# A change to a kernel

A Trainium2 kernel in raw Bass. Each change is traced through the code before it is run; then its result is given, and at the end why.

## The inputs

From the reference program:

~~~python
kernel_name = 'mk_seq_postln_d1_jaxref_r8_88e634'
~~~

The reference program's inputs, by name, type and shape:

~~~text
L0_attn_hidden_states: float32 [4, 512, 256]
L0_attn_Wq: float32 [256, 256]
L0_attn_Wk: float32 [256, 256]
L0_attn_Wv: float32 [256, 256]
L0_attn_Wb: float32 [256, 8]
L0_attn_conv_q: float32 [256, 4]
L0_attn_conv_k: float32 [256, 4]
L0_attn_conv_v: float32 [256, 4]
L0_attn_norm_w: float32 [32]
L0_attn_Wo: float32 [256, 256]
L0_ffn_Wr: float32 [256, 8]
L0_ffn_Wg: float32 [8, 256, 176]
L0_ffn_Wu: float32 [8, 256, 176]
L0_ffn_Wd: float32 [8, 176, 256]
~~~

## The kernel

This version passes the check below. Parts that the changes do not touch are left out, as marked.

~~~python
from contextlib import ExitStack
import concourse.bass as bass
from concourse import mybir
F32 = mybir.dt.float32
F32R = mybir.dt.float32r
F16 = mybir.dt.float16
I32 = mybir.dt.int32
ALU = mybir.AluOpType
ACT = mybir.ActivationFunctionType
AX = mybir.AxisListType
P = 128
B, T, D = 4, 512, 256
H, DH, TAPS = 8, 32, 4
HG, HL = 2, 4
C = 32
NC = T // C
G = HG * NC
KT = D // P
TT = T // P
E, I, TOP = 8, 176, 2
F = E * I
# ... lines 22 to 32 stand in the diff
    return ap.rearrange("p (g i) -> p g i", i=C)
def along(ap, n):
    return ap.unsqueeze(2).broadcast_to((ap.shape[0], ap.shape[1], n))
def build(nc, x, wq, wk, wv, wb, cq, ck, cv, norm_w, wo, wr, wg, wu, wd, out):
    ctx = ExitStack()
    FIRST, LAST = 0, B - 1
    def sb(name, shape, dt=F32):
        return ctx.enter_context(nc.sbuf_tensor(name, shape, dt))
    def sem(name):
        return ctx.enter_context(nc.semaphore(name))
    with ctx:
        w_hi, w_lo = (sb(f"w_{s}", [P, KT, 3, D], F32R) for s in ("hi", "lo"))
        wb_hi, wb_lo = (sb(f"wb_{s}", [P, KT, P], F32R) for s in ("hi", "lo"))
# ... lines 46 to 49 left out
        taps = sb("taps", [P, 3, HG, TAPS])
        norm_col = sb("norm_col", [P, 1])
        ident = sb("ident", [P, P])
        eye = sb("eye", [P, C])
        causal = sb("causal", [P, C])
        before = sb("before", [P, E, E])
        xT_hi, xT_lo = (sb(f"xT_{s}", [P, KT, T], F32R) for s in ("hi", "lo"))
        y = sb("y", [P, 3, HG * T])
        tok = sb("tok", [P, 3, G * C])
        big = sb("big", [P, 2 * G * C])
        bd1, bd2 = (sb(f"bd{j}", [P, 2, G, HL, C], F16) for j in (1, 2))
        halves = [sb(f"halves{j}", [P, 2, G * C], F16) for j in range(2)]
        R_h = sb("R_h", [P, 2, G, 2 * C], F16)
        zb = sb("zb", [P, G * C])
        R = sb("R", [P, G, 2 * C])
# ... lines 65 to 74 stand in the diff
        cw = sb("cw", [P, TT, E])
        sg = sb("sg", [P, 2, I])
# ... lines 77 to 80 left out
        ri2 = sb("ri2", [P, TT], I32)
        xin = y[:, 0, :].rearrange("p (t n) -> p t n", t=TT)
# ... lines 83 to 103 stand in the diff
        of_hi, of_lo = (w[:].rearrange("p k t -> p (k t)") for w in (xT_hi, xT_lo))
        yout = x2
# ... lines 106 to 118 left out
        def loaded(j):
            return 16 * sum(2 if i < E else 1 for i in range(j % 2, j + 1, 2))
        BETWEEN = [range(0, 2), range(2, 6), range(6, 10), range(10, 14)]
# ... lines 122 to 127 stand in the diff
            if e in table and 0 <= t - table[e][0] < TT:
                return t - table[e][0], table[e][1]
            return None
        pa = ctx.enter_context(nc.psum_tensor("pa", [P, 4, BANK], F32))
        pg = [ctx.enter_context(nc.psum_tensor(f"pg{i}", [P, BANK], F32)) for i in range(2)]
        ph = ctx.enter_context(nc.psum_tensor("ph", [P, BANK], F32))
        py = ctx.enter_context(nc.psum_tensor("py", [P, BANK], F32))
        paf = pa[:].rearrange("p r n -> p (r n)")
        pa64 = paf.rearrange("p (g n) -> p g n", n=2 * C)
        names = """ld_x ld_res ld_small ld_w ld_slot0 ld_slot1 st_out
# ... lines 138 to 143 left out
            bdP_done inv_done mul_done TT_done bdT_done mm2_done wu_done mm4_done m_done n_done
            mm3_done qe_done pu_done mt_done bdM_done qet_done bdQe_done s_done rec_done o_ready
# ... lines 146 to 153 stand in the diff
                    step(n)
# ... lines 155 to 157 left out
        def _(sp):
            def load_x(b):
                if b is not FIRST:
                    sp.wait_ge(s["rs_done"], b)
# ... lines 162 to 168 stand in the diff
            def store(b):
                sp.wait_ge(s["out_ok"], (b + 1))
                sp.dma_start(out[bass.ds(b, 1), :, :].rearrange("o (t p) n -> p (o t) n", p=P), yout[:]).then_inc(s["st_out"], 16)
# ... lines 172 to 205 left out
        def _(pe):
            def three(dst, a_hi, a_lo, b_hi, b_lo, first, last):
                pe.matmul(dst, a_hi, b_hi, start=first, stop=False)
                pe.matmul(dst, a_hi, b_lo, start=False, stop=False)
                return pe.matmul(dst, a_lo, b_hi, start=False, stop=last)
            def three16(dst, bd, g, high, low):
                b_hi, b_lo = (bd[:, part, g, :, :].rearrange("p h i -> p (h i)") for part in range(2))
                pe.matmul(dst, b_hi, high, start=True, stop=False)
                pe.matmul(dst, b_hi, low, start=False, stop=False)
# ... lines 215 to 254 stand in the diff
                pe.wait_ge(s["bdT_done"], b + 1)
                pe.wait_ge(s["bdT_low"], b + 1)
                for r in range(4):
                    for g in range(8 * r, 8 * r + 8):
                        last = three16(pa64[:, g, :], bd1, g, R_h[:, 0, g, :], R_h[:, 1, g, :])
# ... lines 260 to 269 left out
                for r in range(4):
                    pe.wait_ge(s["m_done"], 4 * b + r + 1)
                    pe.wait_ge(s["n_done"], 4 * b + r + 1)
# ... lines 273 to 281 stand in the diff
                    pe.wait_ge(s["s_done"], (NC - 1) * b + c)
                    for hg in range(HG):
# ... lines 284 to 291 stand in the diff
                for hg in range(HG):
                    for c in range(NC):
                        last = three16(pa[:, 2 + hg, c * C:(c + 1) * C], bd2, hg * NC + c, S_h[:, 0, hg, c, :], S_h[:, 1, hg, c, :])
                    last.then_inc(s["o_ready"], 1)
# ... lines 296 to 332 left out
            def experts(m, n):
                t, e = divmod(n, E)
                if t < TT:
                    if n >= 2:
                        pe.wait_ge(s["h_done"], TT * E * m + n - 1)
                    for k in range(KT):
                        a, c = (w[:, k, t * P:(t + 1) * P] for w in (x2T_hi, x2T_lo))
                        last = three(pg[e % 2][:, 0:2 * I], a, c, gu_hi[:, k, e, :], gu_lo[:, k, e, :], k == 0, k == KT - 1)
                    last.then_inc(s["gu_ready"], 1)
                if due(TRANSPOSE_AT, n):
                    transposes(m, *due(TRANSPOSE_AT, n))
# ... lines 344 to 371 stand in the diff
            def spread(dst, src, done):
                for q in range(HL):
                    rows = slice(q * C, q * C + C)
                    last = act.activation(dst[rows, 0, :, q, :], blocks(src[rows, 0, :]), ACT.Copy)
                last.then_inc(done, 1)
            def high(b, src, k, done):
# ... lines 378 to 388 stand in the diff
                for j in range(3):
# ... lines 390 to 404 stand in the diff
            def spread_k(b):
# ... lines 406 to 415 stand in the diff
                act.wait_ge(s["A_done"], b + 1)
                act.activation(blocks(pt), pa64[:, :, C:2 * C], ACT.Copy).then_inc(s["pt_done"], 1)
# ... lines 418 to 427 stand in the diff
                for r in range(4):
                    act.wait_ge(s["m_done"], 4 * b + r + 1)
                    act.activation(Nst[:, 8 * r:8 * r + 8, :], pa64[:, 8 * r:8 * r + 8, C:2 * C], ACT.Copy).then_inc(s["n_done"], 1)
# ... lines 431 to 434 left out
                spread(bd1, halves[0], s["bdM_done"])
# ... lines 436 to 441 stand in the diff
            def normalise_o(b):
                act.wait_ge(s["otok_done"], HG * (b + 1))
                act.activation(sqo, otok, ACT.Square).then_inc(s["sqo_done"], 1)
            def take_of(b):
                act.wait_ge(s["of_done"], b + 1)
                act.activation(of_hi, of, ACT.Copy).then_inc(s["of_hi_done"], 1)
            def x2_split(b):
                if b is not FIRST:
                    act.wait_ge(s["gu_ready"], TT * E * b)
# ... lines 451 to 456 stand in the diff
                t, e = divmod(n, E)
# ... lines 458 to 473 left out
            def high_parts(part):
                for j in BETWEEN[part]:
# ... lines 476 to 524 stand in the diff
            def low_starts(b):
                low(b, knf, 0, s["K_hi"], s["K_lo"])
                pool.wait_ge(s["rhs_hi"], b + 1)
                pool.tensor_tensor(rhs_h[1], rhs1, rhs_h[0], ALU.subtract).then_inc(s["rhs_lo"], 1)
                low(b, kn, 1, s["Kt_hi"], s["Kt_lo"])
                pool.wait_ge(s["R_hi"], b + 1)
                pool.tensor_tensor(R_h[:, 1, :, :], R[:], R_h[:, 0, :, :], ALU.subtract).then_inc(s["R_lo"], 1)
# ... lines 532 to 535 left out
            def low_later(b):
                low(b, TTr, 0, s["T_hi"], s["T_lo"])
# ... lines 538 to 545 stand in the diff
            def settled(ins):
                own[0] += 1
                ins.then_inc(s["pool_a"], 1)
# ... lines 549 to 556 left out
            pool.affine_select(out=before[:], in_=before[:], compare_op=ALU.is_gt, fill=0.0, base=0, pattern=[[1, E], [-1, E]], channel_multiplier=0).then_inc(s["const_ok"], 1)
            def low_parts(part):
                for j in BETWEEN[part]:
# ... lines 560 to 577 stand in the diff
                body(b, True)
            body(B - 1, False)
        @block.vector
        def _(dve):
            class Own:
                def __init__(self, semaphore, per_batch):
                    self.sem, self.per, self.n, self.b = semaphore, per_batch, 0, 0
                def begin(self, b, n=0):
                    self.b, self.n = b, n
                def __call__(self, ins):
                    self.n += 1
                    ins.then_inc(self.sem, 1)
                    return self.n
# ... lines 591 to 597 stand in the diff
                guess = i.bitcast(F32)
                for step in range(3):
                    o.wait()
                    o(dve.scalar_tensor_tensor(t, guess, -0.5, guess, ALU.mult, ALU.mult))
# ... lines 602 to 608 stand in the diff
                o(dve.tensor_tensor(m[:, :, 0], st[:, :, 1], st[:, :, 4], ALU.add))
# ... lines 610 to 618 left out
            def spread_low(b, dst, k, before, done):
                dve.wait_ge(before, b + 1)
                for q in range(HL):
                    rows = slice(q * C, q * C + C)
                    last = dve.tensor_copy(dst[rows, 1, :, q, :], blocks(halves[k][rows, 1, :]))
                last.then_inc(done, 1)
            def x_split(b):
# ... lines 626 to 677 stand in the diff
                return prod[:, at:at + rows * size * size].rearrange("p (i c j) -> p i c j", c=size, j=size)
# ... lines 679 to 684 stand in the diff
                own(dve.tensor_copy(X[:, C::2 * C + 2], A[:, C::2 * C + 2]))
                size = 2
                while size < C:
                    pairs = C // (2 * size)
# ... lines 689 to 709 left out
                    size *= 2
# ... lines 711 to 718 stand in the diff
                    dve.tensor_tensor(WU_h[:, 1, gs, :], pa64[:, gs, :], WU_h[:, 0, gs, :], ALU.subtract).then_inc(s["wl_done"], 1)
                for r in range(4):
                    dve.wait_ge(s["mm4_done"], 4 * b + r + 1)
                    gs = slice(8 * r, 8 * r + 8)
                    dve.tensor_tensor(blocks(Mx)[:, gs, :], pa64[:, gs, 0:C], eye[:].unsqueeze(1).broadcast_to((P, 8, C)), ALU.add).then_inc(s["m_done"], 1)
# ... lines 724 to 730 stand in the diff
                    dve.tensor_tensor(blocks(Qe)[:, gs, :], pa64[:, gs, 0:C], blocks(qn)[:, gs, :], ALU.add).then_inc(s["qe_done"], 1)
# ... lines 732 to 737 stand in the diff
                own.wait()
                for c in range(NC - 1):
# ... lines 740 to 742 left out
                    else:
                        dve.wait_ge(s["rec_done"], (NC - 2) * b + c)
                        at = (c % 2) * HG * C
                        product = pa[:, 0, at:at + HG * C].rearrange("p (r n) -> p r n", r=HG)
                        own(dve.tensor_tensor(S_h[:, 0, :, c + 1, :], product, N4[:, :, c, :], ALU.add))
# ... lines 748 to 768 stand in the diff
            def layer_norm(b):
# ... lines 770 to 784 left out
                own.wait()
                moments(own, stats, mv, so[:, 0:TT])
                rsqrt(own, so[:, 0:TT], io[:, 0:TT], to[:, 0:TT], ro[:, 0:TT])
# ... lines 788 to 797 stand in the diff
                own(dve.tensor_reduce(row[:, 0, :], logits, AX.X, ALU.max))
                own.wait()
                dve.tensor_tensor(lg[:], logits, row[:, 0, :].unsqueeze(2).broadcast_to(k3), ALU.subtract).then_inc(s["lm_done"], 1)
# ... lines 801 to 818 left out
                own.wait()
                own(dve.tensor_reduce(row[:, 1, :], rank[:], AX.X, ALU.add))
                own.wait()
# ... lines 822 to 832 stand in the diff
                        dve.wait_ge(s["hT_ready"], NHT * (TT * m + t - 1) + min(((e + 1) * I - 1) // (4 * P) + 1, NHT))
                    dve.wait_ge(s["silu2_done"], TT * E * m + n + 1)
                    dve.scalar_tensor_tensor(h[:, e * I:(e + 1) * I], pg[e % 2][:, I:2 * I], cw[:, t, e:e + 1], sg[:, e % 2, :], ALU.mult, ALU.mult).then_inc(s["h_done"], 1)
# ... lines 836 to 882 left out
            dve.tensor_tensor(wo_lo[:], stage_o, wide(wo_hi[:]), ALU.subtract)
# ... lines 884 to 899 stand in the diff
                        step(n)
# ... lines 901 to 930 stand in the diff
def kernel(**inputs):
# ... lines 932 to 943 left out
~~~

## The check

Each version is built for the chip and then run in the instruction-level simulator with its race detector on. The run must end, and the outputs must be finite and agree with the reference within bounds. A version can fail by a data race, a semaphore race, a deadlock, NaN or inf, wrong values, a read of memory that it has not written, or a refusal by the build. The simulator fills memory that was never written with NaN and refuses most reads of bytes that still belong to an earlier tile.

## Change 1, to the kernel above

~~~diff
--- before.py
+++ after.py
@@ -22,11 +22,12 @@
 FT = F // P
 BANK = 512
 L2_EPS, RMS_EPS, LN_EPS = 1e-6, 1e-5, 1e-5
+V_FLOOR = 1e-6
 MAGIC = float(0x5F3759DF)
 HT_CHUNKS = [(0, 4), (4, 8), (8, FT)]
 NHT = len(HT_CHUNKS)
 STEPS = TT * E + 4
-DVE_PREPARE, DVE_MIX, DVE_EXPERTS = 28, 147, 25
+DVE_PREPARE, DVE_MIX, DVE_EXPERTS = 14, 153, 25
 def wide(ap):
     return ap.bitcast(F32)
 def blocks(ap):
@@ -65,10 +66,10 @@
         A = sb("A", [P, C * C])
         X = sb("X", [P, C * C])
         beta, nbeta, th = sb("beta", [P, G]), sb("nbeta", [P, G]), sb("th", [P, G])
-        ss, rs, rt = sb("ss", [P, 2 * G]), sb("rs", [P, 2 * G]), sb("rt", [P, 2 * G])
-        ri = sb("ri", [P, 2 * G], I32)
-        so, ro, to = sb("so", [P, G]), sb("ro", [P, G]), sb("to", [P, G])
-        io = sb("io", [P, G], I32)
+        ss, rs, rt = (sb(n, [P, 3 * G + HG]) for n in ("ss", "rs", "rt"))
+        ri = sb("ri", [P, 3 * G + HG], I32)
+        v_sum, v_beta, o_eps = sb("v_sum", [P, HG]), sb("v_beta", [P, G]), sb("o_eps", [P, HG])
+        v_row, v_all = th, sb("v_all", [P, 1])
         x2 = sb("x2", [P, TT, D])
         stats, mv = sb("stats", [P, TT, 6]), sb("mv", [P, TT, 2])
         x2T_hi, x2T_lo = (sb(f"x2T_{s}", [P, KT, T], F32R) for s in ("hi", "lo"))
@@ -83,21 +84,24 @@
         sq = y[:].rearrange("p j n -> p (j n)")
         btr = y[:, 2, 0:T]
         xres = y[:, 2, :].rearrange("p (t n) -> p t n", t=TT)
+        v_scale = rs[:, 2 * G:2 * G + HG]
+        so, ro, to, io = (a[:, 2 * G + HG:] for a in (ss, rs, rt, ri))
         kn, TTr, Mx, QeT = (tok[:, 0, :] for _ in range(4))
         qn, Qe = (tok[:, 1, :] for _ in range(2))
         knf, pt = (tok[:, 2, :] for _ in range(2))
         Mt, otok, of = (zb[:] for _ in range(3))
         Y = zb[:, 0:256]
-        pair, tie = (zb[:, j * TT * E * E:(j + 1) * TT * E * E].rearrange("p (t e f) -> p t e f", t=TT, e=E) for j in range(2))
+        scratch = y[:, 1, :]
+        pair, tie = (scratch[:, j * TT * E * E:(j + 1) * TT * E * E].rearrange("p (t e f) -> p t e f", t=TT, e=E) for j in range(2))
         rhs1 = big[:].rearrange("p (g n) -> p g n", n=2 * C)
         prod = big[:]
         wr_raw, wb_raw = (zb[:, j * KT * E:(j + 1) * KT * E].rearrange("p (k e) -> p k e", e=E) for j in range(2))
         S_new = zb[:, 0:HG * C].rearrange("p (r n) -> p r n", r=HG)
-        lg, pr, rank = (zb[:, 2 * TT * E * E + j * TT * E:2 * TT * E * E + (j + 1) * TT * E].rearrange("p (t e) -> p t e", e=E) for j in range(3))
-        row = zb[:, 2 * TT * E * E + 3 * TT * E:2 * TT * E * E + 3 * TT * E + 4 * TT].rearrange("p (j t) -> p j t", t=TT)
+        lg, pr, rank = (scratch[:, 2 * TT * E * E + j * TT * E:2 * TT * E * E + (j + 1) * TT * E].rearrange("p (t e) -> p t e", e=E) for j in range(3))
+        row = scratch[:, 2 * TT * E * E + 3 * TT * E:2 * TT * E * E + 3 * TT * E + 4 * TT].rearrange("p (j t) -> p j t", t=TT)
         Nst, PU = (big[:, j * G * C:(j + 1) * G * C].rearrange("p (g n) -> p g n", n=C) for j in range(2))
         on, sqo = big[:, 0:G * C], big[:, G * C:2 * G * C]
-        x1 = big[:, 0:TT * D].rearrange("p (t n) -> p t n", t=TT)
+        x1 = xres
         WU_h = R[:].rearrange("p g n -> p (g n)").bitcast(F16).rearrange("p (s g n) -> p s g n", s=2, n=2 * C)
         rhs_h = [a.bitcast(F16).rearrange("p (g n) -> p g n", n=2 * C) for a in (A[:], zb[:])]
         S_h = A[:].bitcast(F16).rearrange("p (s r c n) -> p s r c n", s=2, r=HG, c=NC)
@@ -122,6 +126,7 @@
         def earlier(b, k):
             return not isinstance(b, int) or b >= k
         TRANSPOSE_AT = {4: (0, 0), 7: (0, 1), 1: (1, 2)}
+        EARLY = 2
         DOWN_AT = {5: (0, 0), 0: (1, 1), 2: (1, 2)}
         def due(table, n):
             t, e = divmod(n, E)
@@ -146,8 +151,15 @@
             otok_done sqo_done ro_done on_done of_done of_hi_done of_lo_done wo_ready x1_done pm_done down_done x2_done
             x2T_ready x2T_hi_done x2T_lo_done lg_ready lm_done exp_done cw_done
             gu_ready silu2_done h_done hT_ready hT_hi_done hT_lo_done y1_done out_ok
-            dve_p dve_a dve_m pool_a""".split()
+            roots_done dve_0 dve_p dve_a dve_m pool_a""".split()
         s = {n: sem(n) for n in names}
+        PROJECT_AT = {1: 0, 2: 1, 3: 2, 4: 3, 5: 4, 6: 5, 8: 6}
+        BETA_AT = 2
+        CONVOLVE_AT = {3 + n: (2 * n, 2 * n + 1) for n in range(9)}
+        EXPERT_AT = {c: 22 + c - 8 for c in range(8, NC - 1)}
+        TAIL = 29
+        def bank_of(n):
+            return 1 + (n + 2) % 3
         def steps(step, first, last):
             if step:
                 for n in range(first, last):
@@ -162,7 +174,7 @@
                 sp.dma_start(xin[:], x[bass.ds(b, 1), :, :].rearrange("o (t p) n -> p (o t) n", p=P)).then_inc(s["ld_x"], 16)
             def load_res(b):
                 if b is not LAST:
-                    sp.wait_ge(s["tok_done"], 3 * (b + 2))
+                    sp.wait_ge(s["sq_done"], 3 * (b + 2))
                 else:
                     sp.wait_ge(s["x1_done"], b)
                 sp.dma_start(xres[:], x[bass.ds(b, 1), :, :].rearrange("o (t p) n -> p (o t) n", p=P)).then_inc(s["ld_res"], 16)
@@ -215,40 +227,35 @@
                 return pe.matmul(dst, b_lo, high, start=False, stop=True)
             def x_transposes(b):
                 pe.wait_ge(s["ld_x"], 16 * (b + 1))
-                if b is not FIRST:
-                    pe.wait_ge(s["proj_free"], 7 * b)
-                if earlier(b, 2):
-                    pe.wait_ge(s["cw_done"], b - 1)
                 for k in range(KT):
                     for t in range(TT):
-                        last = pe.transpose(pa[:, k, t * P:(t + 1) * P], xin[:, t, k * P:(k + 1) * P], ident[:])
+                        last = pe.transpose(pa[:, 1 + k, t * P:(t + 1) * P], xin[:, t, k * P:(k + 1) * P], ident[:])
                     last.then_inc(s["xT_ready"], 1)
-            def projections(b):
-                pe.wait_ge(s["xT_lo_done"], KT * (b + 1))
-                for n in range(7):
-                    if n >= 4:
-                        pe.wait_ge(s["proj_free"], 7 * b + n - 3)
-                    dst = pa[:, (n + 2) % 4, :]
-                    for k in range(KT):
-                        if n == 0:
-                            a, c = wb_hi[:, k, :], wb_lo[:, k, :]
-                        else:
-                            j, hg = divmod(n - 1, HG)
-                            a, c = (w[:, k, j, hg * P:(hg + 1) * P] for w in (w_hi, w_lo))
-                        last = three(dst, a, c, xT_hi[:, k, :], xT_lo[:, k, :], k == 0, k == KT - 1)
-                    last.then_inc(s["proj_ready"], 1)
+            def projection(b, n):
+                if n == 0:
+                    pe.wait_ge(s["xT_lo_done"], KT * (b + 1))
+                if n >= 3:
+                    pe.wait_ge(s["proj_free"], 7 * b + n - 2)
+                for k in range(KT):
+                    if n == 0:
+                        a, c = wb_hi[:, k, :], wb_lo[:, k, :]
+                    else:
+                        j, hg = divmod(n - 1, HG)
+                        a, c = (w[:, k, j, hg * P:(hg + 1) * P] for w in (w_hi, w_lo))
+                    last = three(pa[:, bank_of(n), :], a, c, xT_hi[:, k, :], xT_lo[:, k, :], k == 0, k == KT - 1)
+                last.then_inc(s["proj_ready"], 1)
             def gram(b):
-                if b is not LAST:
-                    pe.wait_ge(s["proj_free"], 7 * (b + 2))
+                if b is FIRST:
+                    pe.wait_ge(s["proj_free"], 7)
                 else:
-                    pe.wait_ge(s["cw_done"], b)
+                    pe.wait_ge(s["lm_done"], b)
                 pe.wait_ge(s["rhs_lo"], b + 1)
                 pe.wait_ge(s["bdK_done"], b + 1)
                 pe.wait_ge(s["bdK_low"], b + 1)
                 for g in range(G):
                     last = three16(pa64[:, g, :], bd1, g, rhs_h[0][:, g, :], rhs_h[1][:, g, :])
                 last.then_inc(s["mm1_done"], 1)
-            def solve(b):
+            def solve(b, step, prepares):
                 pe.wait_ge(s["R_lo"], b + 1)
                 pe.wait_ge(s["A_done"], b + 1)
                 pe.wait_ge(s["pt_done"], b + 1)
@@ -273,9 +280,12 @@
                     for g in range(8 * r, 8 * r + 8):
                         last = three16(pa64[:, g, :], bd2, g, WU_h[:, 0, g, :], WU_h[:, 1, g, :])
                     last.then_inc(s["mm3_done"], 1)
-            def recurrence(b, step):
+                steps(step, 20, 22)
                 pe.wait_ge(s["qe_done"], 4 * (b + 1))
                 pe.wait_ge(s["pu_done"], 4 * (b + 1))
+                if prepares:
+                    x_transposes(b + 1)
+            def recurrence(b, step, prepares):
                 pe.wait_ge(s["bdM_done"], b + 1)
                 pe.wait_ge(s["bdM_low"], b + 1)
                 for c in range(1, NC - 1):
@@ -284,8 +294,13 @@
                         at = (c % 2) * HG * C + hg * C
                         last = three16(pa[:, 0, at:at + C], bd1, hg * NC + c, S_h[:, 0, hg, c, :], S_h[:, 1, hg, c, :])
                     last.then_inc(s["rec_done"], 1)
-                    step(c)
-            def outputs(b):
+                    if prepares and c in PROJECT_AT:
+                        projection(b + 1, PROJECT_AT[c])
+                    if step and c in EXPERT_AT:
+                        step(EXPERT_AT[c])
+            def outputs(b, prepares):
+                if prepares:
+                    pe.wait_ge(s["proj_free"], 7 * (b + 2))
                 pe.wait_ge(s["bdQe_done"], b + 1)
                 pe.wait_ge(s["bdQe_low"], b + 1)
                 pe.wait_ge(s["s_done"], (NC - 1) * (b + 1))
@@ -344,28 +359,27 @@
                 if due(DOWN_AT, n):
                     down(m, *due(DOWN_AT, n))
             def body(b, prepares, step):
-                if prepares:
-                    x_transposes(b + 1)
-                    projections(b + 1)
-                steps(step, 0, 2)
                 gram(b)
-                steps(step, 2, 18)
-                solve(b)
-                recurrence(b, lambda c: steps(step, 17 + c, 18 + c) if c < 11 else None)
-                outputs(b)
-                steps(step, 28, STEPS)
+                steps(step, EARLY, 20)
+                solve(b, step, prepares)
+                recurrence(b, step, prepares)
+                outputs(b, prepares)
+                steps(step, TAIL, STEPS)
                 out_projection(b)
                 router(b)
+                if b is FIRST:
+                    pe.wait_ge(s["split_ok"], 2)
+                steps(lambda n: experts(b, n), 0, EARLY)
             pe.wait_ge(s["const_ok"], 1)
             pe.wait_ge(s["split_ok"], 1)
             x_transposes(0)
-            projections(0)
+            for n in range(7):
+                projection(0, n)
             body(0, True, None)
-            pe.wait_ge(s["split_ok"], 2)
             with pe.Fori(1, B - 1) as b:
                 body(b, True, lambda n: experts(b - 1, n))
             body(B - 1, False, lambda n: experts(B - 2, n))
-            for n in range(STEPS):
+            for n in range(EARLY, STEPS):
                 experts(B - 1, n)
         @block.scalar
         def _(act):
@@ -378,11 +392,9 @@
                 act.activation(halves[k][:, 0, :], src, ACT.Copy).then_inc(done, 1)
                 act.wait_ge(done, b + 1)
             def x_split(b):
-                if earlier(b, 2):
-                    act.wait_ge(s["wo_ready"], TT * (b - 1))
                 for k in range(KT):
                     act.wait_ge(s["xT_ready"], KT * b + k + 1)
-                    act.activation(xT_hi[:, k, :], pa[:, k, :], ACT.Copy).then_inc(s["xT_hi_done"], 1)
+                    act.activation(xT_hi[:, k, :], pa[:, 1 + k, :], ACT.Copy).then_inc(s["xT_hi_done"], 1)
             def taps_and_silu(b):
                 act.wait_ge(s["proj_free"], 7 * b + 1)
                 act.activation(blocks_of_beta(th), btr.rearrange("p (c r) -> p r c", r=C)[:, 0:HG, :], ACT.Tanh, scale=0.5).then_inc(s["th_done"], 1)
@@ -390,15 +402,19 @@
                     for hg in range(HG):
                         n = HG * j + hg
                         act.wait_ge(s["proj_ready"], 7 * b + n + 2)
-                        act.activation(y[:, j, hg * T:(hg + 1) * T], pa[:, (n + 3) % 4, :], ACT.Copy,
+                        act.activation(y[:, j, hg * T:(hg + 1) * T], pa[:, bank_of(n + 1), :], ACT.Copy,
                                        scale=taps[:, j, hg, TAPS - 1:TAPS]).then_inc(s["tap_done"], 1)
                     if j:
                         silu(b, j - 1)
-                silu(b, 2)
-            def squares(b):
-                for j in range(2):
-                    act.wait_ge(s["tok_done"], 3 * b + j + 1)
+            def square(b, j):
+                act.wait_ge(s["tok_done"], 3 * b + j + 1)
+                if j < 2:
                     act.activation(sq[:, j * 1024:(j + 1) * 1024], tok[:, j, :], ACT.Square).then_inc(s["sq_done"], 1)
+                else:
+                    for hg in range(HG):
+                        v = y[:, 2, hg * T:(hg + 1) * T]
+                        last = act.activation(v, v, ACT.Square, accum_out=v_sum[:, hg:hg + 1])
+                    last.then_inc(s["sq_done"], 1)
             def silu(b, j):
                 act.wait_ge(s["proj_free"], 7 * b + 1 + HG * (j + 1))
                 act.activation(y[:, j, :], y[:, j, :], ACT.Silu).then_inc(s["silu_done"], 1)
@@ -406,10 +422,11 @@
                 act.wait_ge(s["knf_done"], b + 1)
                 high(b, knf, 0, s["K_hi"])
                 spread(bd1, halves[0], s["bdK_done"])
-                act.wait_ge(s["rhs1_done"], b + 1)
+                act.wait_ge(s["rhs1_done"], 2 * (b + 1))
                 act.activation(rhs_h[0], rhs1, ACT.Copy).then_inc(s["rhs_hi"], 1)
+            def high_k_tokens(b):
+                high(b, kn, 1, s["Kt_hi"])
             def spread_k_tokens(b):
-                high(b, kn, 1, s["Kt_hi"])
                 spread(bd2, halves[1], s["bdKt_done"])
                 act.activation(R_h[:, 0, :, :], R[:], ACT.Copy).then_inc(s["R_hi"], 1)
             def take_p(b):
@@ -418,10 +435,11 @@
                 act.wait_ge(s["bdKt_low"], b + 1)
                 act.wait_ge(s["pm_done"], b + 1)
                 high(b, pt, 1, s["P_hi"])
-            def take_solved(b):
+            def take_solved(b, step, prepares):
                 act.wait_ge(s["TT_done"], b + 1)
                 high(b, TTr, 0, s["T_hi"])
                 spread(bd1, halves[0], s["bdT_done"])
+                steps(step, 18, 20)
                 for r in range(4):
                     act.wait_ge(s["mm2_done"], 4 * b + r + 1)
                     act.activation(WU_h[:, 0, 8 * r:8 * r + 8, :], pa64[:, 8 * r:8 * r + 8, :], ACT.Copy).then_inc(s["wu_done"], 1)
@@ -436,6 +454,9 @@
                 for r in range(4):
                     act.wait_ge(s["qe_done"], 4 * b + r + 1)
                     act.activation(PU[:, 8 * r:8 * r + 8, :], pa64[:, 8 * r:8 * r + 8, C:2 * C], ACT.Copy).then_inc(s["pu_done"], 1)
+                steps(step, 20, 22)
+                if prepares:
+                    x_split(b + 1)
                 act.wait_ge(s["qet_done"], b + 1)
                 high(b, QeT, 1, s["Q_hi"])
                 spread(bd2, halves[1], s["bdQe_done"])
@@ -451,6 +472,7 @@
                 for k in range(KT):
                     act.wait_ge(s["x2T_ready"], KT * b + k + 1)
                     act.activation(x2T_hi[:, k, :], pa[:, k, :], ACT.Copy).then_inc(s["x2T_hi_done"], 1)
+            def exponential(b):
                 act.wait_ge(s["lm_done"], b + 1)
                 act.activation(pr[:], lg[:], ACT.Exp).then_inc(s["exp_done"], 1)
             def experts(m, n):
@@ -476,49 +498,65 @@
                     act.wait_ge(s[f"ld_slot{j % 2}"], loaded(j))
                     act.activation(PIECES[j][0], slot(j), ACT.Copy).then_inc(s["mul_done"], 1)
             def body(b, prepares, step):
-                if prepares:
-                    x_split(b + 1)
-                spread_k(b)
-                if prepares:
-                    taps_and_silu(b + 1)
-                spread_k_tokens(b)
-                steps(step, 0, 2)
                 take_p(b)
-                steps(step, 2, 18)
+                steps(step, EARLY, 18)
                 if step is None:
                     high_parts(1)
                     high_parts(2)
-                take_solved(b)
-                steps(step, 18, 28)
-                if prepares:
-                    squares(b + 1)
+                take_solved(b, step, prepares)
+                if prepares:
+                    taps_and_silu(b + 1)
+                steps(step, 22, 26)
+                if prepares:
+                    silu(b + 1, 2)
+                steps(step, 26, TAIL)
+                if prepares:
+                    square(b + 1, 0)
+                    square(b + 1, 1)
+                steps(step, TAIL, TAIL + 1)
+                if prepares:
+                    square(b + 1, 2)
+                steps(step, TAIL + 1, TAIL + 2)
+                normalise_o(b)
+                steps(step, TAIL + 2, 33)
+                take_of(b)
                 if step is None:
                     high_parts(3)
-                normalise_o(b)
-                steps(step, 28, STEPS)
-                take_of(b)
+                steps(step, 33, STEPS)
                 x2_split(b)
+                if prepares:
+                    spread_k(b + 1)
+                    high_k_tokens(b + 1)
+                exponential(b)
+                if prepares:
+                    spread_k_tokens(b + 1)
+                steps(lambda n: experts(b, n), 0, EARLY)
             x_split(0)
             taps_and_silu(0)
-            squares(0)
+            silu(0, 2)
+            for j in range(3):
+                square(0, j)
+            spread_k(0)
+            high_k_tokens(0)
+            spread_k_tokens(0)
             high_parts(0)
             body(0, True, None)
             with act.Fori(1, B - 1) as b:
                 body(b, True, lambda n: experts(b - 1, n))
             body(B - 1, False, lambda n: experts(B - 2, n))
-            for n in range(STEPS):
+            for n in range(EARLY, STEPS):
                 experts(B - 1, n)
         @block.gpsimd
         def _(pool):
+            def scale_v(b):
+                pool.wait_ge(s["rs_done"], b + 1)
+                pool.tensor_tensor(R[:, :, C:2 * C], blocks(tok[:, 2, :]), along(v_beta[:], C), ALU.mult).then_inc(s["norm_done"], 1)
             def normalise(b):
                 k_rs, q_rs = rs[:, 0:G], rs[:, G:2 * G]
-                pool.wait_ge(s["rs_done"], b + 1)
                 pool.tensor_tensor(blocks(kn), blocks(tok[:, 0, :]), along(k_rs, C), ALU.mult).then_inc(s["norm_done"], 1)
-                pool.wait_ge(s["norm_done"], 4 * b + 1)
+                pool.wait_ge(s["norm_done"], 4 * b + 2)
                 pool.tensor_tensor(R[:, :, 0:C], blocks(kn), along(nbeta[:], C), ALU.mult).then_inc(s["norm_done"], 1)
                 pool.tensor_tensor(blocks(qn), blocks(tok[:, 1, :]), along(q_rs, C), ALU.mult).then_inc(s["norm_done"], 1)
-                pool.wait_ge(s["tok_done"], 3 * (b + 1))
-                pool.tensor_tensor(R[:, :, C:2 * C], blocks(tok[:, 2, :]), along(beta[:], C), ALU.mult).then_inc(s["norm_done"], 1)
             def low(b, src, k, before, done):
                 pool.wait_ge(before, b + 1)
                 pool.tensor_tensor(halves[k][:, 1, :], src, halves[k][:, 0, :], ALU.subtract).then_inc(done, 1)
@@ -538,8 +576,9 @@
                 low(b, Mt, 0, s["M_hi"], s["M_lo"])
                 low(b, QeT, 1, s["Q_hi"], s["Q_lo"])
             def normalise_o(b):
-                pool.wait_ge(s["ro_done"], b + 1)
-                pool.tensor_tensor(blocks(on), blocks(otok), along(ro[:], C), ALU.mult).then_inc(s["on_done"], 1)
+                pool.wait_ge(s["roots_done"], b + 2)
+                pool.tensor_tensor(blocks(on), blocks(otok), along(ro, C), ALU.mult).then_inc(s["on_done"], 1)
+            def low_of(b):
                 pool.wait_ge(s["of_hi_done"], b + 1)
                 pool.tensor_tensor(of_lo, of, wide(of_hi), ALU.subtract).then_inc(s["of_lo_done"], 1)
             own = [0]
@@ -560,18 +599,24 @@
                     pool.wait_ge(s["mul_done"], j + 1)
                     pool.tensor_tensor(PIECES[j][1], slot(j), wide(PIECES[j][0]), ALU.subtract).then_inc(s["stage_free"], 1)
             def body(b, prepares, first=False):
-                low_starts(b)
                 mask_p(b)
                 if first:
                     low_parts(1)
                     low_parts(2)
                 low_later(b)
+                normalise_o(b)
+                if prepares:
+                    scale_v(b + 1)
+                low_of(b)
+                if prepares:
+                    normalise(b + 1)
                 if first:
                     low_parts(3)
-                normalise_o(b)
-                if prepares:
-                    normalise(b + 1)
+                if prepares:
+                    low_starts(b + 1)
+            scale_v(0)
             normalise(0)
+            low_starts(0)
             low_parts(0)
             body(0, True, True)
             with pool.Fori(1, B - 1) as b:
@@ -591,7 +636,7 @@
                 def wait(self, k=None):
                     dve.wait_ge(self.sem, self.per * self.b + (self.n if k is None else k))
             own_p, own, own_m = Own(s["dve_p"], DVE_PREPARE), Own(s["dve_a"], DVE_MIX), Own(s["dve_m"], DVE_EXPERTS)
-            def rsqrt(o, a, i, t, r, done=None, scale=None):
+            def rsqrt(o, a, i, t, r, done=None):
                 o(dve.tensor_scalar(i, a.bitcast(I32), 1, None, ALU.logical_shift_right))
                 o.wait()
                 o(dve.tensor_scalar(i, i, -1.0, MAGIC, ALU.mult, ALU.add))
@@ -602,7 +647,11 @@
                     o.wait()
                     o(dve.tensor_tensor(t, t, a, ALU.mult))
                     o.wait()
-                    o(dve.scalar_tensor_tensor(r, t, 1.5, guess, ALU.add, ALU.mult))
+                    ins = dve.scalar_tensor_tensor(r, t, 1.5, guess, ALU.add, ALU.mult)
+                    if step == 2 and done:
+                        ins.then_inc(done, 1)
+                        return
+                    o(ins)
                     guess = r
                 o.wait()
             def moments(o, st, m, var):
@@ -626,52 +675,55 @@
                 own_p.begin(b)
                 for k in range(KT):
                     dve.wait_ge(s["xT_hi_done"], KT * b + k + 1)
-                    dve.tensor_tensor(xT_lo[:, k, :], pa[:, k, :], wide(xT_hi[:, k, :]), ALU.subtract).then_inc(s["xT_lo_done"], 1)
-            def convolve(b):
+                    dve.tensor_tensor(xT_lo[:, k, :], pa[:, 1 + k, :], wide(xT_hi[:, k, :]), ALU.subtract).then_inc(s["xT_lo_done"], 1)
+            def take_beta(b):
                 dve.wait_ge(s["proj_ready"], 7 * b + 1)
-                dve.transpose(btr, pa[:, 2, :]).then_inc(s["proj_free"], 1)
-                for j in range(3):
-                    last = [0, 0]
-                    for shift in range(1, TAPS):
-                        for hg in range(HG):
-                            n = HG * j + hg
-                            if shift == 1:
-                                dve.wait_ge(s["tap_done"], 6 * b + n + 1)
-                            else:
-                                own_p.wait(last[hg])
-                            at = y[:, j, hg * T + shift:(hg + 1) * T]
-                            ins = dve.scalar_tensor_tensor(at, pa[:, (n + 3) % 4, 0:T - shift], taps[:, j, hg, TAPS - 1 - shift:TAPS - shift], at, ALU.mult, ALU.add)
-                            if shift == TAPS - 1:
-                                ins.then_inc(s["proj_free"], 1)
-                            else:
-                                last[hg] = own_p(ins)
-                    if j == 0:
-                        dve.wait_ge(s["th_done"], b + 1)
-                        own_p(dve.tensor_scalar(beta[:], th[:], 0.5, 0.5, ALU.mult, ALU.add))
-                        own_p(dve.tensor_scalar(nbeta[:], th[:], -0.5, -0.5, ALU.mult, ALU.add))
-            def norms(b):
-                if earlier(b, 1):
-                    dve.wait_ge(s["Q_lo"], b)
-                for j in range(3):
-                    to_tokens(b, j)
+                dve.transpose(btr, pa[:, bank_of(0), :]).then_inc(s["proj_free"], 1)
+            def convolve(b, part):
+                n, tap = divmod(part, TAPS - 1)
+                (j, hg), shift = divmod(n, HG), tap + 1
+                if tap == 0:
+                    dve.wait_ge(s["tap_done"], 6 * b + n + 1)
+                else:
+                    own_p.wait()
+                at = y[:, j, hg * T + shift:(hg + 1) * T]
+                ins = dve.scalar_tensor_tensor(at, pa[:, bank_of(n + 1), 0:T - shift], taps[:, j, hg, TAPS - 1 - shift:TAPS - shift], at, ALU.mult, ALU.add)
+                if shift == TAPS - 1:
+                    ins.then_inc(s["proj_free"], 1)
+                else:
+                    own_p(ins)
+                if n == 2 * HG - 1 and shift == TAPS - 1:
+                    dve.wait_ge(s["th_done"], b + 1)
+                    own_p(dve.tensor_scalar(beta[:], th[:], 0.5, 0.5, ALU.mult, ALU.add))
+                    own_p(dve.tensor_scalar(nbeta[:], th[:], -0.5, -0.5, ALU.mult, ALU.add))
+            def sum_squares(o, b):
                 for j in range(2):
-                    dve.wait_ge(s["sq_done"], 2 * b + j + 1)
-                    k = own_p(dve.tensor_reduce(ss[:, j * G:(j + 1) * G], blocks(sq[:, j * 1024:(j + 1) * 1024]), AX.X, ALU.add))
-                own_p.wait()
-                own_p(dve.tensor_scalar(ss[:], ss[:], L2_EPS, None, ALU.add))
-                own_p.wait()
-                rsqrt(own_p, ss[:], ri[:], rt[:], rs[:])
+                    dve.wait_ge(s["sq_done"], 3 * b + j + 1)
+                    o(dve.tensor_reduce(ss[:, j * G:(j + 1) * G], blocks(sq[:, j * 1024:(j + 1) * 1024]), AX.X, ALU.add))
+                dve.wait_ge(s["sq_done"], 3 * b + 3)
+                pairs = v_sum[:].unsqueeze(1).broadcast_to((P, C // HG, HG))
+                o(dve.transpose(v_row[:], pairs))
+                o.wait()
+                o(dve.tensor_reduce(v_all[:], v_row[:], AX.X, ALU.add))
+                o.wait()
+                o(dve.transpose(v_row[:], v_all[:].broadcast_to((P, C))))
+                o(dve.tensor_scalar(ss[:, 0:2 * G], ss[:, 0:2 * G], L2_EPS, None, ALU.add))
+                o.wait()
+                o(dve.tensor_scalar(ss[:, 2 * G:2 * G + HG], v_row[:, 0:HG], 1.0 / (T * DH), V_FLOOR, ALU.mult, ALU.add))
+            def scales(b):
+                dve.wait_ge(s["roots_done"], b + 1)
+                dve.tensor_tensor(v_beta[:].rearrange("p (r c) -> p r c", r=HG), beta[:].rearrange("p (r c) -> p r c", r=HG), along(v_scale, NC), ALU.mult)
                 dve.tensor_scalar(rs[:, G:2 * G], rs[:, G:2 * G], float(DH) ** -0.5, None, ALU.mult).then_inc(s["rs_done"], 1)
-                assert own_p.n == DVE_PREPARE, own_p.n
             def to_tokens(b, j):
                 dve.wait_ge(s["silu_done"], 3 * b + j + 1)
                 dve.transpose(tok[:, j, :], y[:, j, :]).then_inc(s["tok_done"], 1)
             def k_to_channels(b):
-                own.begin(b)
-                dve.wait_ge(s["norm_done"], 4 * (b + 1))
+                dve.wait_ge(s["norm_done"], 4 * b + 2)
                 dve.transpose(knf, kn).then_inc(s["knf_done"], 1)
             def to_channels(b):
-                own(dve.transpose(rhs1[:, :, 0:C], R[:, :, 0:C]))
+                dve.wait_ge(s["norm_done"], 4 * b + 3)
+                dve.transpose(rhs1[:, :, 0:C], R[:, :, 0:C]).then_inc(s["rhs1_done"], 1)
+                dve.wait_ge(s["norm_done"], 4 * (b + 1))
                 dve.transpose(rhs1[:, :, C:2 * C], blocks(qn)).then_inc(s["rhs1_done"], 1)
             A3, X3 = (m[:].rearrange("p (i j) -> p i j", j=C) for m in (A, X))
             def cube(at, rows, size):
@@ -679,6 +731,7 @@
             def Y3(k, size):
                 return Y[:, k * size * size:(k + 1) * size * size].rearrange("p (i j) -> p i j", j=size)
             def invert(b, step):
+                own.begin(b)
                 dve.wait_ge(s["mm1_done"], b + 1)
                 dve.transpose(A[:].rearrange("p (i j) -> p i j", j=C), pa64[:, :, 0:C].rearrange("p g i -> p i g")).then_inc(s["A_done"], 1)
                 dve.wait_ge(s["A_done"], b + 1)
@@ -711,8 +764,9 @@
                 own.wait()
                 dve.wait_ge(s["R_lo"], b + 1)
                 dve.transpose(blocks(TTr).rearrange("p g i -> p i g"), X3[:]).then_inc(s["TT_done"], 1)
-            def take_m(b):
+            def take_m(b, step):
                 spread_low(b, bd1, 0, s["T_lo"], s["bdT_low"])
+                steps(step, 18, 20)
                 for r in range(4):
                     dve.wait_ge(s["wu_done"], 4 * b + r + 1)
                     gs = slice(8 * r, 8 * r + 8)
@@ -724,7 +778,7 @@
                 spread_low(b, bd2, 1, s["P_lo"], s["bdP_low"])
                 dve.wait_ge(s["m_done"], 4 * (b + 1))
                 dve.transpose(Mt, Mx).then_inc(s["mt_done"], 1)
-            def recurrence(b, step):
+            def recurrence(b, step, prepares):
                 for r in range(4):
                     dve.wait_ge(s["mm3_done"], 4 * b + r + 1)
                     gs = slice(8 * r, 8 * r + 8)
@@ -732,6 +786,9 @@
                 dve.wait_ge(s["qe_done"], 4 * (b + 1))
                 dve.transpose(QeT, Qe).then_inc(s["qet_done"], 1)
                 spread_low(b, bd1, 0, s["M_lo"], s["bdM_low"])
+                steps(step, 20, 22)
+                if prepares:
+                    x_split(b + 1)
                 N4 = Nst.rearrange("p (r c) n -> p r c n", r=HG)
                 own(dve.memset(S_h[:, :, :, 0, :], 0.0))
                 dve.wait_ge(s["n_done"], 4 * (b + 1))
@@ -748,21 +805,30 @@
                         own(dve.tensor_tensor(S_new[:], product, N4[:, :, c, :], ALU.add))
                     own.wait()
                     dve.tensor_tensor(S_h[:, 1, :, c + 1, :], S_new[:], S_h[:, 0, :, c + 1, :], ALU.subtract).then_inc(s["s_done"], 1)
-                    step(c)
+                    if c == 1:
+                        spread_low(b, bd2, 1, s["Q_lo"], s["bdQe_low"])
+                    if prepares and c == BETA_AT:
+                        take_beta(b + 1)
+                    if prepares and c in CONVOLVE_AT:
+                        for part in CONVOLVE_AT[c]:
+                            convolve(b + 1, part)
+                    if step and c in EXPERT_AT:
+                        step(EXPERT_AT[c])
             def take_output(b):
                 for hg in range(HG):
                     dve.wait_ge(s["o_ready"], HG * b + hg + 1)
                     dve.wait_ge(s["pu_done"], 4 * (b + 1))
                     gs = slice(hg * NC, (hg + 1) * NC)
                     dve.tensor_tensor(blocks(otok)[:, gs, :], pa[:, 2 + hg, :].rearrange("p (c n) -> p c n", n=C), PU[:, gs, :], ALU.add).then_inc(s["otok_done"], 1)
-            def normalise_o(b):
+            def roots(b):
+                own(dve.scalar_tensor_tensor(o_eps[:], v_scale, RMS_EPS, v_scale, ALU.mult, ALU.mult))
                 dve.wait_ge(s["sqo_done"], b + 1)
-                own(dve.tensor_reduce(so[:, 0:G], blocks(sqo), AX.X, ALU.add))
-                own.wait()
-                own(dve.tensor_scalar(so[:, 0:G], so[:, 0:G], 1.0 / DH, RMS_EPS, ALU.mult, ALU.add))
-                own.wait()
-                rsqrt(own, so[:, 0:G], io[:, 0:G], to[:, 0:G], ro[:, 0:G])
-                dve.tensor_copy(to[:, 0:1], so[:, 0:1]).then_inc(s["ro_done"], 1)
+                own(dve.tensor_reduce(so, blocks(sqo), AX.X, ALU.add))
+                own.wait()
+                so3 = so.rearrange("p (r c) -> p r c", r=HG)
+                own(dve.scalar_tensor_tensor(so3, so3, 1.0 / DH, along(o_eps[:], NC), ALU.mult, ALU.add))
+                own.wait()
+                rsqrt(own, ss[:], ri[:], rt[:], rs[:], s["roots_done"])
             def o_to_channels(b):
                 dve.wait_ge(s["on_done"], b + 1)
                 dve.transpose(of, on).then_inc(s["of_done"], 1)
@@ -788,10 +854,11 @@
                 for t in range(TT):
                     ins = dve.tensor_scalar(x2[:, t, :], x1[:, t, :], mv[:, t, 0:1], ro[:, t:t + 1], ALU.subtract, ALU.mult)
                 ins.then_inc(s["x2_done"], 1)
-            def route(b):
+            def x2_low(b):
                 for k in range(KT):
                     dve.wait_ge(s["x2T_hi_done"], KT * b + k + 1)
                     dve.tensor_tensor(x2T_lo[:, k, :], pa[:, k, :], wide(x2T_hi[:, k, :]), ALU.subtract).then_inc(s["x2T_lo_done"], 1)
+            def route(b):
                 logits = pa[:, 2, 0:TT * E].rearrange("p (t e) -> p t e", e=E)
                 k3, k4 = (P, TT, E), (P, TT, E, E)
                 dve.wait_ge(s["lg_ready"], b + 1)
@@ -822,11 +889,11 @@
                 own(dve.reciprocal(row[:, 2, :], row[:, 1, :]))
                 own.wait()
                 dve.tensor_tensor(cw[:], rank[:], row[:, 2, :].unsqueeze(2).broadcast_to(k3), ALU.mult).then_inc(s["cw_done"], 1)
-                assert own.n == DVE_MIX, own.n
+                assert b is LAST or own.n == DVE_MIX, own.n
             def experts(m, n):
                 t, e = divmod(n, E)
+                own_m.begin(m, 0 if n == 0 else own_m.n)
                 if n == 0:
-                    own_m.begin(m)
                     dve.wait_ge(s["cw_done"], m + 1)
                 if t < TT:
                     if t:
@@ -884,16 +951,7 @@
             dve.tensor_tensor(wb_lo[:], wb_wide[:], wide(wb_hi[:]), ALU.subtract).then_inc(s["split_ok"], 1)
             dve.wait_ge(s["split_ok"], 1)
             def body(b, prepares, step):
-                k_to_channels(b)
-                if prepares:
-                    x_split(b + 1)
-                to_channels(b)
-                spread_low(b, bd1, 0, s["K_lo"], s["bdK_low"])
-                if prepares:
-                    convolve(b + 1)
-                spread_low(b, bd2, 1, s["Kt_lo"], s["bdKt_low"])
-                steps(step, 0, 2)
-                place = iter(range(2, 18))
+                place = iter(range(EARLY, 18))
                 def within_inversion():
                     n = next(place, None)
                     if step and n is not None:
@@ -901,30 +959,60 @@
                 invert(b, within_inversion)
                 for n in place:
                     steps(step, n, n + 1)
-                take_m(b)
-                recurrence(b, lambda c: steps(step, 17 + c, 18 + c) if 1 <= c < 11 else None)
-                spread_low(b, bd2, 1, s["Q_lo"], s["bdQe_low"])
-                if prepares:
-                    norms(b + 1)
+                take_m(b, step)
+                recurrence(b, step, prepares)
+                if prepares:
+                    dve.wait_ge(s["Q_lo"], b + 1)
+                    for j in range(3):
+                        to_tokens(b + 1, j)
+                steps(step, TAIL, TAIL + 1)
                 take_output(b)
-                normalise_o(b)
-                steps(step, 28, STEPS)
+                steps(step, TAIL + 1, TAIL + 2)
+                if prepares:
+                    sum_squares(own, b + 1)
+                roots(b)
+                if prepares:
+                    scales(b + 1)
+                steps(step, TAIL + 2, 33)
                 o_to_channels(b)
+                steps(step, 33, STEPS)
                 if step is None:
                     dve.wait_ge(s["stage_free"], len(PIECES))
                     dve.tensor_copy(rs2[:, 0:1], va2[:, 0:1]).then_inc(s["split_ok"], 1)
                 layer_norm(b)
+                if prepares:
+                    k_to_channels(b + 1)
+                x2_low(b)
+                if prepares:
+                    to_channels(b + 1)
+                    spread_low(b + 1, bd1, 0, s["K_lo"], s["bdK_low"])
                 route(b)
+                if prepares:
+                    spread_low(b + 1, bd2, 1, s["Kt_lo"], s["bdKt_low"])
+                steps(lambda n: experts(b, n), 0, EARLY)
+            own_0 = Own(s["dve_0"], 0)
+            dve.memset(ss[:], 1.0)
             dve.memset(va2[:], 0.0).then_inc(k0, 1)
             dve.wait_ge(k0, 4)
             x_split(0)
-            convolve(0)
-            norms(0)
+            take_beta(0)
+            for part in range(3 * HG * (TAPS - 1)):
+                convolve(0, part)
+            for j in range(3):
+                to_tokens(0, j)
+            sum_squares(own_0, 0)
+            own_0.wait()
+            rsqrt(own_0, ss[:], ri[:], rt[:], rs[:], s["roots_done"])
+            scales(0)
+            k_to_channels(0)
+            to_channels(0)
+            spread_low(0, bd1, 0, s["K_lo"], s["bdK_low"])
+            spread_low(0, bd2, 1, s["Kt_lo"], s["bdKt_low"])
             body(0, True, None)
             with dve.Fori(1, B - 1) as b:
                 body(b, True, lambda n: experts(b - 1, n))
             body(B - 1, False, lambda n: experts(B - 2, n))
-            for n in range(STEPS):
+            for n in range(EARLY, STEPS):
                 experts(B - 1, n)
 NAMES = ["hidden_states", "Wq", "Wk", "Wv", "Wb", "conv_q", "conv_k", "conv_v", "norm_w", "Wo"]
 _INS = [f"L0_attn_{n}" for n in NAMES] + [f"L0_ffn_{n}" for n in ("Wr", "Wg", "Wu", "Wd")]
~~~

### Trace

1. The diff, hunk by hunk.
 - Constants: V_FLOOR is added, DVE_PREPARE goes 28→14 and DVE_MIX 147→153.
 - SBUF: ss/rs/rt/ri widen to 98 columns, and so/ro/to/io become their tails. v_sum, v_beta, o_eps and v_all are new, and v_row aliases th.
 - Views: the router scratch moves from zb to y[:,1], and x1 moves from big to xres, which is y[:,2].
 - Tables: EARLY, PROJECT_AT, BETA_AT, CONVOLVE_AT, EXPERT_AT, TAIL and bank_of are added, with semaphores roots_done and dve_0.
 - SP: load_res waits on sq_done instead of tok_done; its LAST branch stays.
 - PE: x transposes move to banks 1 and 2, projections rotate over banks 1–3 inside the recurrence, and gram waits on lm_done.
 - ACT: a third square with accum_out, and new placement of spread_k and the silus.
 - Pool: scale_v is split from normalise, and low_starts runs one body earlier.
 - DVE: convolution in parts, sum_squares, scales, one merged rsqrt in roots, and early expert steps.

2. DVE_PREPARE. There are 3·2 = 6 projections of three taps, two of them counted by own_p, so 12, plus beta and nbeta: 14. CONVOLVE_AT covers c = 3..11, two parts each, 18 = 3·HG·(TAPS-1). The constant agrees.

3. DVE_MIX. Removed: one own in to_channels and 2 + 11 in normalise_o, 14 in all. Added: sum_squares 7, and roots 3 plus rsqrt 10 (its last op goes to `done`), 20 in all. 147 + 6 = 153. In the LAST body the seven are absent, which `b is LAST or` admits, and no later batch base follows.

4. roots_done. The prologue gives 1, and body b raises it to b+2. `scales(b+1)` and Pool's normalise_o(b) both wait for b+2, which matches. ss columns 66..97 are first read by the prologue's rsqrt; `dve.memset(ss[:], 1.0)` writes them, ahead of the va2 memset whose k0 is waited on.

5. Is the v arithmetic right? Input row j of the first block transpose alternates hg 0 and 1. After it row i holds hg = i%2 over 32 channels, the reduce sums them, and the second transpose spreads both sums to every row. With v scaled by vs, o scales by vs, and o_eps = RMS_EPS·vs² makes the RMS norm identical. o_eps reads v_scale before rsqrt rewrites rs. Values hold. The input `pairs` is (128,16,2) against an output of (128,32). The element counts agree, but whether the builder accepts the differing ranks is not visible.

6. Could the projection chain deadlock? For batch b+1, PE emits projection 0 at c=1, 1 at c=2, 2 at c=3 and 3 at c=4. Projection 3 reuses bank 3 and waits for proj_free +1, which take_beta gives at DVE c=2. Projection 4 at c=5 needs +2, and convolve part 2 runs at DVE c=4. Projection 5 at c=6 needs +3, given by part 5 at c=5. Projection 6 at c=8 needs +4, given by part 8 at c=7. DVE's part 15 at c=10 needs tap 6, which needs projection 6 at PE c=8. ACT's silu 1 needs +5, reached at DVE c=8 before `step(22)`. ACT's silu 2 needs +7, reached at c=11, after ACT has already issued step 25. No cycle appears.

7. Banks. The recurrence uses columns 0..127 of bank 0 only. x_transposes into banks 1 and 2 follow `qe_done` and `pu_done` at 4(b+1), the last readers. outputs writes banks 2 and 3 after proj_free 7(b+2). Since PSUM must be guarded by bank and quadrant, per the Trainium skill's PSUM page, these waits are the needed ones.

8. gram now waits for lm_done instead of cw_done. The printed reads of `logits` are the max and the subtract that raises lm_done. Part of route is left out, so this stays open without counting against the change.

9. Pool and tokens. norm_done counts v, k, R, q as 1 to 4; k_to_channels waits 4b+2 and to_channels waits 4b+3 and then 4(b+1). knf overwrites tok[:,2] only after scale_v's increment. v_beta is rewritten after DVE has waited for 4(b+1). R is overwritten after mm3 has read WU_h, because roots_done follows PE's outputs. rhs_h[1] in zb is written after of was read: rhs_hi follows take_of on ACT, and on Pool normalise waits for a norm_done increment issued after low_of and ahead of this write.

10. y[:,1] as scratch needs 512 + 96 + 16 = 624 of 1024 columns. It is written after sum_squares read it, and next overwritten by taps reached only through DVE's later x_split.

11. x1 = xres puts x1 in y[:,2], the destination of load_res. Who may overwrite it? For b = 1 or 2, `sp.wait_ge(s["sq_done"], 3 * (b + 2))` waits for batch b+1's v square. That comes after take_beta and convolve, which DVE issues after layer_norm(b-1). These are ordered.

12. For LAST the branch is still `sp.wait_ge(s["x1_done"], b)` with b = 3. One increment per batch is implied by that value, so 3 is met in batch 2, once x1 has been formed there. Formerly x1 stood in big, so xres was dead at that point. Now batch 2's x1 is itself in y[:,2]; layer_norm(2) must still compute moments from it and run `dve.tensor_scalar(x2[:, t, :], x1[:, t, :], mv[:, t, 0:1], ro[:, t:t + 1], ...)`, after a whole rsqrt chain.

13. Does anything else hold that DMA back? ld_res is not a wait on SP's side, and sq_done is not waited on in this branch. The increment of x1_done and SP's call order are in lines left out. A store(2) placed ahead would wait for out_ok 3, which follows x2. The printed wait alone orders the load after x1 is made, not after it is read. DMA traffic and VectorE reads of the same bytes are ordered only by a semaphore, as the Trainium skill's architecture overview says of independent engines.

14. Remaining places: own_m restarts at n = 0 and carries its count across bodies, and the rest of EXPERT_AT (22..28) agrees on PE, ACT and DVE. SBUF growth is a few hundred bytes.

15. Weighing: the chain of counts and banks closes. The fault that stands is the last residual load into y[:,2], which overlaps DVE's reads of batch 2's x1, because the LAST wait was written for an x1 held elsewhere. The forecast is an unordered DMA write against a VectorE read, tempered by the unseen SP order and the place of x1_done.

Verdict before the run: it fails with a data race (chance of passing: 36 in 100).

### Result

The version failed with a data race.

~~~text
RaceCondition: Single-core race (core 0)
WRITE(y) without proper synchronization with prior op READ(y) which is DVE instruction #929, but this WRITE is only synchronized with DVE instructions through #928. The current op is SDMA packets on HWDGE queue of SP (qSPDynamicHW) engines 0,1,2,3,4,5,6,7,8,9,10,11,12,13,14,15 (#44 on engine 0).
Prior Instruction I-6304 : DVE BNStats wait:S[dve_a]>=R[DVE_tmp_6301] out=[dt.float32@stats_set:[[24, 128], [1, 6]]] in=[dt.float32@y_set+2048:[[3072, 128], [1, 256]]]  update:S[dve_a]++1
Current Instruction I-124 :  SP DMACopy wait:S[x1_done]>=3 out=[dt.float32@y_set+2048:[[3072, 128], [256, 4], [1, 256]]] in=[dt.float32@in_L0_attn_hidden_states_set+393216:[[256, 128], [32768, 4], [1, 256]]] queue=qSPDynamicHW mode=Copy oob_is_err=True cce_op=AluOpType.bypass single_packet=False ant_dge_precooked=True  update:S[ld_res]+=16
~~~

## Trying a fix

Steps 11 to 13 found this. I-124 is the LAST residual load, released by `x1_done>=3`. It writes y from offset 2048, where I-6304, DVE #929, still reads x1 with BNStats. A repair must wait for x1's last read, which `x2_done` marks once per batch.

~~~diff
--- before.py
+++ after.py
@@ -177,5 +177,5 @@
                     sp.wait_ge(s["sq_done"], 3 * (b + 2))
                 else:
-                    sp.wait_ge(s["x1_done"], b)
+                    sp.wait_ge(s["x2_done"], b)
                 sp.dma_start(xres[:], x[bass.ds(b, 1), :, :].rearrange("o (t p) n -> p (o t) n", p=P)).then_inc(s["ld_res"], 16)
             def store(b):
~~~

`x2_done` reaches 3 on batch 2's last normalising instruction, after the statistics and every printed read of x1. Batch 2's store already needs that x2, and batch 3's x1 alone needs this load, so no cycle should arise. The fourth increment should follow the load. The likelier risk is a hidden fault in the last body or in route's left-out lines, where `gram` now waits only for `lm_done`. Chance of passing: 84 in 100.

The patched version passed the check.

The run confirms that waiting on `x2_done` closes the race and hides no second fault from this check; the patched version was not run on a chip. It cures the fault and keeps the change whole. The last load can no longer overlap batch 2's reads of x1, an overlap that was itself the fault. That "batch 3's x1 alone needs this load" is a guess at left-out lines. No other printed place needs mending.

## Why change 1 failed

The deciding rule comes from the code and the Trainium skill's architecture overview: engines run in parallel, ordered only by semaphores, so a wait on a semaphore raised when a value is written does not cover its later reads. Before the change x1 stood in `big`, and the residual buffer was dead once x1 had been formed. A chip would be exposed too: batch 3's input could replace x1 before x2 is computed. Not run.

The trace in hindsight. Steps 11 to 13 decided it. Step 14 says "SBUF growth is a few hundred bytes"; the printed shapes alone give (4·98 − 4·96)·4 + 148 = 180 bytes per partition.

Step 12 inferred the count of `x1_done` from the waited value, and step 13 left SP's call order open, since both stand in left-out lines; the message confirms the unordered DMA. The doubts of steps 5 and 8, the ranks of `pairs` and gram's wait on `lm_done`, stand unchanged in the patched version, so the check accepts both; that settles nothing about a chip.

To carry over. When a value moves into a buffer that a DMA refills, re-examine every wait that guards the refill, the branch for the last batch included: a semaphore raised when the value is written does not cover its later reads.
